# Reordering of the query blocks (1, 2, 3, 0) through attention, output projection and FFN, with the projection schedule moved to match and the last score-maximum transposes deferred into the joint loop

A Trainium2 kernel in Tile, reviewed for correctness before it was run.

## The reference

~~~python
import numpy as np
import jax
import jax.numpy as jnp
def _softmax(x, axis=-1):
    return jax.nn.softmax(x, axis=axis)
def _gelu(x):
    return jax.nn.gelu(x, approximate=True)
def _silu(x):
    return jax.nn.silu(x)
def _sigmoid(x):
    return jax.nn.sigmoid(x)
def _layernorm(x, axis=-1, eps=1e-05):
    m = jnp.mean(x, axis=axis, keepdims=True)
    v = jnp.var(x, axis=axis, keepdims=True)
    return (x - m) / jnp.sqrt(v + eps)
def _scatter_add(tgt, idx, src, axis=0):
    return tgt.at[idx].add(src)
def _segment_sum(src, seg, n):
    return jax.ops.segment_sum(src, seg, n)
kernel_name = 'mk_prb_d1_jaxref_r4_515a58'
def setup_inputs(seed: int=0):
    np.random.seed(seed)
    _w = jnp.asarray
    def _L0_attn_setup():
        import jax, jax.numpy as jnp
        import numpy as np
        E2M1_GRID = jnp.array([0.0, 0.5, 1.0, 1.5, 2.0, 3.0, 4.0, 6.0], dtype=jnp.float32)
        E2M1_MIDS = (E2M1_GRID[1:] + E2M1_GRID[:-1]) / 2.0
        FP4_MAX = 6.0
        FP8_E4M3_MAX = 448.0
        def nvfp4_quant_dequant(w):
            O, I = w.shape
            w16 = w.reshape(O, I // 128, 8, 16)
            amax128 = jnp.max(jnp.abs(w16), axis=(-2, -1))
            outer = amax128 / (FP4_MAX * FP8_E4M3_MAX)
            outer = jnp.where(outer > 0, outer, 1.0)
            amax16 = jnp.max(jnp.abs(w16), axis=-1)
            inner = amax16 / FP4_MAX / outer[..., None]
            inner = inner.astype(jnp.float8_e4m3fn).astype(jnp.float32)
            scale = outer[..., None] * inner
            safe = jnp.where(scale > 0, scale, 1.0)[..., None]
            code = w16 / safe
            a = jnp.abs(code)
            idx = jnp.searchsorted(E2M1_MIDS, a)
            q = E2M1_GRID[idx] * jnp.sign(code)
            return (q * scale[..., None]).reshape(O, I)
        key = jax.random.key(seed)
        k0, k1, k2 = jax.random.split(key, 3)
        B, S, H = (2, 512, 512)
        hidden_states = jax.random.normal(k0, (B, S, H), dtype=jnp.float32)
        w_qkv = jax.random.normal(k1, (3 * H, H), dtype=jnp.float32) * 0.023
        w_o = jax.random.normal(k2, (H, H), dtype=jnp.float32) * 0.023
        w_qkv = nvfp4_quant_dequant(w_qkv)
        w_o = nvfp4_quant_dequant(w_o)
        return {'hidden_states': hidden_states, 'w_qkv': w_qkv, 'w_o': w_o}
    _L0_attn_in = _L0_attn_setup()
    def _L0_ffn_setup():
        import jax, jax.numpy as jnp
        import numpy as np
        BLOCK_SIZE = 32
        HIDDEN_SIZE = 512
        MLP_DIM = 4096
        NVFP4_LUT = jnp.array([0.0, 0.5, 1.0, 1.5, 2.0, 3.0, 4.0, 6.0, 0.0, -0.5, -1.0, -1.5, -2.0, -3.0, -4.0, -6.0], dtype=jnp.float32)
        def dequant_nvfp4(W_packed, scales, block=BLOCK_SIZE):
            N = W_packed.shape[0]
            low = W_packed & 15
            high = W_packed >> 4 & 15
            idx = jnp.stack([low, high], axis=-1).reshape(N, -1)
            vals = NVFP4_LUT[idx]
            K = vals.shape[1]
            vals = vals.reshape(N, K // block, block) * scales[:, :, None]
            return vals.reshape(N, K)
        key = jax.random.key(seed)
        ks = jax.random.split(key, 7)
        x = jax.random.normal(ks[0], (4, 32, HIDDEN_SIZE), dtype=jnp.float32)
        gate_W_packed = jax.random.randint(ks[1], (MLP_DIM, HIDDEN_SIZE // 2), 0, 64, dtype=jnp.int32)
        gate_scales = jax.random.uniform(ks[2], (MLP_DIM, HIDDEN_SIZE // BLOCK_SIZE), dtype=jnp.float32) * 0.1 + 0.001
        up_W_packed = jax.random.randint(ks[3], (MLP_DIM, HIDDEN_SIZE // 2), 0, 64, dtype=jnp.int32)
        up_scales = jax.random.uniform(ks[4], (MLP_DIM, HIDDEN_SIZE // BLOCK_SIZE), dtype=jnp.float32) * 0.1 + 0.001
        down_W_packed = jax.random.randint(ks[5], (HIDDEN_SIZE, MLP_DIM // 2), 0, 64, dtype=jnp.int32)
        down_scales = jax.random.uniform(ks[6], (HIDDEN_SIZE, MLP_DIM // BLOCK_SIZE), dtype=jnp.float32) * 0.1 + 0.001
        return {'x': x, 'gate_W_packed': gate_W_packed, 'gate_scales': gate_scales, 'up_W_packed': up_W_packed, 'up_scales': up_scales, 'down_W_packed': down_W_packed, 'down_scales': down_scales}
    _L0_ffn_in = _L0_ffn_setup()
    _d = {'L0_attn_hidden_states': _L0_attn_in['hidden_states'], 'L0_attn_w_qkv': _L0_attn_in['w_qkv'], 'L0_attn_w_o': _L0_attn_in['w_o'], 'L0_ffn_gate_W_packed': _L0_ffn_in['gate_W_packed'], 'L0_ffn_gate_scales': _L0_ffn_in['gate_scales'], 'L0_ffn_up_W_packed': _L0_ffn_in['up_W_packed'], 'L0_ffn_up_scales': _L0_ffn_in['up_scales'], 'L0_ffn_down_W_packed': _L0_ffn_in['down_W_packed'], 'L0_ffn_down_scales': _L0_ffn_in['down_scales']}
    _x0 = _d['L0_attn_hidden_states']
    _d['L0_attn_hidden_states'] = jax.random.normal(jax.random.fold_in(jax.random.key(seed), 1), (1, 2048, 512), dtype=_x0.dtype)
    del _x0
    return _d
def reference(L0_attn_hidden_states, L0_attn_w_qkv, L0_attn_w_o, L0_ffn_gate_W_packed, L0_ffn_gate_scales, L0_ffn_up_W_packed, L0_ffn_up_scales, L0_ffn_down_W_packed, L0_ffn_down_scales):
    def _L0_attn_ref(hidden_states, w_qkv, w_o):
        import jax, jax.numpy as jnp
        import numpy as np
        E2M1_GRID = jnp.array([0.0, 0.5, 1.0, 1.5, 2.0, 3.0, 4.0, 6.0], dtype=jnp.float32)
        E2M1_MIDS = (E2M1_GRID[1:] + E2M1_GRID[:-1]) / 2.0
        FP4_MAX = 6.0
        FP8_E4M3_MAX = 448.0
        def nvfp4_quant_dequant(w):
            O, I = w.shape
            w16 = w.reshape(O, I // 128, 8, 16)
            amax128 = jnp.max(jnp.abs(w16), axis=(-2, -1))
            outer = amax128 / (FP4_MAX * FP8_E4M3_MAX)
            outer = jnp.where(outer > 0, outer, 1.0)
            amax16 = jnp.max(jnp.abs(w16), axis=-1)
            inner = amax16 / FP4_MAX / outer[..., None]
            inner = inner.astype(jnp.float8_e4m3fn).astype(jnp.float32)
            scale = outer[..., None] * inner
            safe = jnp.where(scale > 0, scale, 1.0)[..., None]
            code = w16 / safe
            a = jnp.abs(code)
            idx = jnp.searchsorted(E2M1_MIDS, a)
            q = E2M1_GRID[idx] * jnp.sign(code)
            return (q * scale[..., None]).reshape(O, I)
        B, S, H = hidden_states.shape
        num_heads = 16
        head_dim = H // num_heads
        qkv = jnp.einsum('bsh,oh->bso', hidden_states, w_qkv)
        qkv = qkv.reshape(B, S, 3, num_heads, head_dim)
        qkv = jnp.transpose(qkv, (2, 0, 3, 1, 4))
        q, k, v = (qkv[0], qkv[1], qkv[2])
        scale = 1.0 / jnp.sqrt(jnp.float32(head_dim))
        scores = jnp.einsum('bhqd,bhkd->bhqk', q, k) * scale
        causal = jnp.tril(jnp.ones((S, S), dtype=bool))
        scores = jnp.where(causal, scores, jnp.finfo(scores.dtype).min)
        probs = jax.nn.softmax(scores, axis=-1)
        attn = jnp.einsum('bhqk,bhkd->bhqd', probs, v)
        attn = jnp.transpose(attn, (0, 2, 1, 3)).reshape(B, S, H)
        return jnp.einsum('bsh,oh->bso', attn, w_o)
    def _L0_ffn_ref(x, gate_W_packed, gate_scales, up_W_packed, up_scales, down_W_packed, down_scales):
        import jax, jax.numpy as jnp
        import numpy as np
        BLOCK_SIZE = 32
        HIDDEN_SIZE = 512
        MLP_DIM = 4096
        NVFP4_LUT = jnp.array([0.0, 0.5, 1.0, 1.5, 2.0, 3.0, 4.0, 6.0, 0.0, -0.5, -1.0, -1.5, -2.0, -3.0, -4.0, -6.0], dtype=jnp.float32)
        def dequant_nvfp4(W_packed, scales, block=BLOCK_SIZE):
            N = W_packed.shape[0]
            low = W_packed & 15
            high = W_packed >> 4 & 15
            idx = jnp.stack([low, high], axis=-1).reshape(N, -1)
            vals = NVFP4_LUT[idx]
            K = vals.shape[1]
            vals = vals.reshape(N, K // block, block) * scales[:, :, None]
            return vals.reshape(N, K)
        B, S, H = x.shape
        xt = x.reshape(B * S, H)
        Wg = dequant_nvfp4(gate_W_packed, gate_scales)
        Wu = dequant_nvfp4(up_W_packed, up_scales)
        Wd = dequant_nvfp4(down_W_packed, down_scales)
        gate = jnp.einsum('th,nh->tn', xt, Wg)
        up = jnp.einsum('th,nh->tn', xt, Wu)
        gelu = jnp.tanh(0.7978845608028654 * (gate + 0.044715 * gate ** 3)) * gate * 0.5 + gate * 0.5
        inter = gelu * up
        out = jnp.einsum('tn,hn->th', inter, Wd)
        return out.reshape(B, S, H)
    x = L0_attn_hidden_states
    xn = _layernorm(x, axis=-1)
    x = x + _L0_attn_ref(xn, L0_attn_w_qkv, L0_attn_w_o) + _L0_ffn_ref(xn, L0_ffn_gate_W_packed, L0_ffn_gate_scales, L0_ffn_up_W_packed, L0_ffn_up_scales, L0_ffn_down_W_packed, L0_ffn_down_scales)
    return x
_drawn_inputs = setup_inputs
def setup_inputs(seed=0):
    import zlib
    import numpy as np
    out = dict(_drawn_inputs(seed))
    spreads = {}
    factors = {'L0_attn_w_qkv': 8.0, 'L0_attn_w_o': 8.0}
    for name, (base, spread) in spreads.items():
        noise = np.random.default_rng([zlib.crc32(name.encode()), seed]).standard_normal(out[name].shape)
        drawn = base * np.exp(spread * noise) if base else spread * noise
        out[name] = jnp.asarray(drawn.astype(out[name].dtype))
    for name, factor in factors.items():
        out[name] = (out[name] * factor).astype(out[name].dtype)
    return out
~~~

## The kernel before

This version passed the check below.

~~~python
import math
from contextlib import ExitStack
import concourse.bass as bass
import concourse.tile as tile
from concourse import mybir
from concourse._compat import with_exitstack
from concourse.masks import make_causal_mask, make_identity
F16 = mybir.dt.float16
BF16 = mybir.dt.bfloat16
F32 = mybir.dt.float32
F32R = mybir.dt.float32r
I32 = mybir.dt.int32
AF = mybir.ActivationFunctionType
ALU = mybir.AluOpType
AX = mybir.AxisListType
PSUM = bass.MemoryType.PSUM
P = 128
S = 2048
H = 512
HEADS = 16
D = H // HEADS
NT = S // P
TB = 512
NTB = S // TB
NK = H // P
NOG = H // P
NP = HEADS // 2
FF = 4096
GN = 512
NG = FF // GN
NC = GN // P
EPS = 1e-5
MASKED = -3.0e38
SPLIT = 2.0**-12
HIGH = 0xFFFFF000 - (1 << 32)
TRUE = 2.0**14
HIGH_SCALE = (1.0 + SPLIT) * TRUE
MIXED_SCALE = -TRUE / SPLIT
STEPS = NTB * (NTB + 1) * 2
@with_exitstack
def block_kernel(
    ctx: ExitStack,
    tc: tile.TileContext,
    x: bass.AP,
    w_qk: bass.AP,
    w_v: bass.AP,
    w_o: bass.AP,
    packed: bass.AP,
    scales: bass.AP,
    out: bass.AP,
):
    nc = tc.nc
    const = ctx.enter_context(tc.tile_pool(name="const", bufs=1))
    ident = const.tile([P, P], F32, tag="ident", name="ident")
    make_identity(nc, ident)
    mask_qk = const.tile([P, TB], F32, tag="mask_qk", name="mask_qk")
    nc.vector.memset(mask_qk[:, : TB - P], 0.0)
    make_causal_mask(nc, mask_qk[:, TB - P :], mask_val=MASKED)
    ident_h = const.tile([P, P], BF16, tag="ident_h", name="ident_h")
    nc.vector.tensor_copy(ident_h, ident)
    ones_h = const.tile([P, P], BF16, tag="ones_h", name="ones_h")
    nc.vector.memset(ones_h, 1.0)
    ones = const.tile([P, D], F32, tag="ones", name="ones")
    nc.vector.memset(ones, 1.0)
    late = ctx.enter_context(tc.tile_pool(name="late", bufs=1, side="right"))
    aT = [
        [late.tile([P, TB], F32, tag=f"aT{og}_{b}", name=f"aT{og}_{b}") for b in range(NTB)]
        for og in range(NOG)
    ]
    norm_stack = ExitStack()
    norm = norm_stack.enter_context(tc.tile_pool(name="norm", bufs=1, side="right"))
    xnT = [norm.tile([P, NK, TB], F32, tag=f"xnT{b}", name=f"xnT{b}") for b in range(NTB)]
    with (
        tc.manual_schedule(),
        tc.tile_pool(name="small", bufs=4) as small,
        tc.tile_pool(name="wa", bufs=2) as wa,
        tc.tile_pool(name="vals", bufs=1) as vals,
        tc.tile_pool(name="qk", bufs=10) as qkp,
        tc.tile_pool(name="tops", bufs=6) as topsp,
        tc.tile_pool(name="neg", bufs=8) as negp,
        tc.tile_pool(name="probs", bufs=4) as probs,
        tc.tile_pool(name="sums", bufs=5) as sump,
        tc.tile_pool(name="clip", bufs=2) as clipp,
        tc.tile_pool(name="ps_s", bufs=3, space=PSUM) as ps_s,
        tc.tile_pool(name="ps_t", bufs=3, space=PSUM) as ps_t,
        tc.tile_pool(name="ps_m", bufs=1, space=PSUM) as ps_m,
    ):
        turn = [0]
        def spare(dtype, name):
            i = (turn[0] + 1) % 2
            return ps_m.tile([P, TB], dtype, tag=f"m{i}", name=name)
        v = [vals.tile([P, 4, H], F32, tag=f"v{b}", name=f"v{b}") for b in range(NTB)]
        parts = [vals.tile([P, 4, P], BF16, tag=f"parts{i}", name=f"parts{i}") for i in range(4)]
        for i in range(4):
            nc.gpsimd.memset(parts[i], 0.0)
        def load_qk(og):
            w = wa.tile([P, NK, 2, P], F32, tag="wqk", name=f"wqk{og}")
            nc.sync.dma_start(out=w, in_=w_qk[og].rearrange("p (k a o) -> p k a o", k=NK, a=2))
            return w
        qT, kT = {}, {}
        def project(og, b, which):
            for _ in project_halves(og, b, which):
                pass
        def project_halves(og, b, which):
            w = wqk[og]
            ps = spare(F32, f"ps_qk{og}_{b}_{which}")
            for k in range(NK):
                nc.tensor.matmul(
                    ps,
                    lhsT=w[:, k, which, :],
                    rhs=xnT[b][:, k, :],
                    start=(k == 0),
                    stop=(k == NK - 1),
                )
                if k == 1:
                    yield
            t = qkp.tile([P, TB], F32, tag=f"qk{which}", name=f"qk{which}_{og}_{b}")
            (qT, kT)[which][og, b] = t
            if which == 0:
                nc.scalar.activation(t, ps, AF.Copy, scale=1.0 / math.sqrt(D))
            else:
                nc.scalar.copy(t, ps)
            yield
        units, steps = [], []
        for qb in range(NTB):
            units += [(qb, i, c) for i in range(4) for c in range(qb)]
            units += [(qb, i, qb) for i in reversed(range(4))]
            steps += [(qb, kt) for kt in range(4 * qb + 4)]
        left = {(p, qb): 4 * (qb + 1) for p in range(NP) for qb in range(NTB)}
        tops, negs = {}, {}
        def rows_of(p, h):
            j = 2 * (p % 2) + h
            return slice(D * j, D * (j + 1))
        def tile_of(pool, name):
            return pool.tile([P, TB], F32, tag="s" if pool is ps_s else "t", name=name)
        def score_rows(p, n, pool):
            qb, i, c = units[n]
            w = TB if c < qb else (i + 1) * P
            tiles = []
            for h in range(2):
                rows = rows_of(p, h)
                ps = tile_of(pool, f"ps_s{p}_{n}_{h}")
                nc.tensor.matmul(
                    ps[:, :w],
                    lhsT=qT[p // 2, qb][rows, i * P : (i + 1) * P],
                    rhs=kT[p // 2, c][rows, :w],
                    start=True,
                    stop=True,
                )
                tiles.append(ps)
            return tiles
        def maxima(p, n, tiles):
            qb, i, c = units[n]
            if (p, qb) not in tops:
                tops[p, qb] = topsp.tile([P, 4, 2, NTB], F32, tag="tops", name=f"tops{p}_{qb}")
            w = TB if c < qb else (i + 1) * P
            for h, ps in enumerate(tiles):
                top = tops[p, qb][:, i, h, c : c + 1]
                if c == qb:
                    nc.vector.tensor_tensor_reduce(
                        ps[:, :w], ps[:, :w], mask_qk[:, TB - w :], 1.0, MASKED,
                        ALU.add, ALU.max, top,
                    )
                else:
                    nc.vector.tensor_reduce(top, ps[:, :w], AX.X, ALU.max)
            left[p, qb] -= 1
            if left[p, qb] == 0:
                split(p, qb)
        due, tick = [], [0]
        def split(p, qb):
            negm = negp.tile([P, 4, 2], F32, tag="negm", name=f"negm{p}_{qb}")
            nc.vector.tensor_reduce(
                negm, tops[p, qb][:, :, :, : qb + 1], AX.X, ALU.max, negate=True
            )
            buf = parts[2 * (p % 2) + qb % 2]
            part = buf.rearrange("p i (h w) -> p i h w", h=4)[:, :, 2 * (p % 2) : 2 * (p % 2) + 2]
            for j in range(3):
                nc.gpsimd.tensor_copy(part[:, :, :, j], negm)
                if j < 2:
                    nc.gpsimd.tensor_tensor(negm, negm, part[:, :, :, j], ALU.subtract)
            due.append((tick[0] + 4, p, qb, buf))
        def rows_from_parts():
            _, p, qb, buf = due.pop(0)
            og, half = p // 2, slice(64 * (p % 2), 64 * (p % 2 + 1))
            if p < 2:
                pt = ps_t.tile([P, TB], BF16, tag="t", name=f"pm{p}_{qb}")
            else:
                pt = spare(BF16, f"pm{p}_{qb}")
            for i in range(4):
                nc.tensor.transpose(pt[:, i * P : (i + 1) * P], buf[:, i, :], ident_h)
            if (og, qb) not in negs:
                negs[og, qb] = negp.tile([P, TB], BF16, tag="neg", name=f"neg{og}_{qb}")
            nc.scalar.copy(negs[og, qb][half], pt[half])
        def rows_when_due():
            if due and tick[0] >= due[0][0]:
                rows_from_parts()
            tick[0] += 1
        def score_cols(p, n, pool):
            qb, kt = steps[n]
            c0 = max(0, kt - 4 * qb) * P
            tiles = []
            for h in range(2):
                first = rows_of(p, h).start
                rows = slice(first, first + 3)
                ps = tile_of(pool, f"ps_t{p}_{n}_{h}")
                nc.tensor.matmul(
                    ps[:, c0:],
                    lhsT=ones_h[rows, :],
                    rhs=negs[p // 2, qb][rows, c0:],
                    start=True,
                    stop=False,
                )
                tiles.append(ps)
            return tiles
        def add_scores(p, n, tiles):
            qb, kt = steps[n]
            c0 = max(0, kt - 4 * qb) * P
            for h, ps in enumerate(tiles):
                rows = rows_of(p, h)
                nc.tensor.matmul(
                    ps[:, c0:],
                    lhsT=kT[p // 2, kt // 4][rows, (kt % 4) * P : (kt % 4 + 1) * P],
                    rhs=qT[p // 2, qb][rows, c0:],
                    start=False,
                    stop=True,
                )
        def exponentials(p, n, tiles):
            qb, kt = steps[n]
            c0 = max(0, kt - 4 * qb) * P
            prob = probs.tile([P, 2, TB], F32, tag="prob", name=f"prob{p}_{n}")
            if kt < 4 * qb:
                for h, ps in enumerate(tiles):
                    nc.scalar.activation(prob[:, h, :], ps, AF.Exp)
                return prob
            clip = clipp.tile([P, 2, P], F32, tag="clip", name=f"clip{p}_{n}")
            for h, ps in enumerate(tiles):
                nc.scalar.activation(clip[:, h], ps[:, c0 : c0 + P], AF.Relu, scale=-1.0)
                if c0 + P < TB:
                    nc.scalar.activation(prob[:, h, c0 + P :], ps[:, c0 + P :], AF.Exp)
            diag = prob[:, :, c0 : c0 + P]
            nc.scalar.activation(diag, clip, AF.Exp, scale=-1.0)
            nc.gpsimd.affine_select(
                out=diag,
                in_=diag,
                compare_op=ALU.is_ge,
                fill=0.0,
                base=0,
                pattern=[[0, 2], [1, P]],
                channel_multiplier=-1,
            )
            return prob
        avs, sums = {}, {}
        def attend(p, n, prob):
            qb, kt = steps[n]
            if kt == 0:
                turn[0] = (NTB * p + qb) % 2 if p < NP - 2 else p % 2
                avs[p, qb] = ps_m.tile([P, TB], F32, tag=f"m{turn[0]}", name=f"av{p}_{qb}")
            av = avs[p, qb]
            c0 = max(0, kt - 4 * qb) * P
            for h in range(4):
                head = 2 * p + h % 2
                nc.tensor.matmul(
                    av[D * h : D * (h + 1), c0:],
                    lhsT=v[kt // 4][:, kt % 4, D * head : D * (head + 1)] if h < 2 else ones,
                    rhs=prob[:, h % 2, c0:],
                    start=(kt == 0),
                    stop=(kt == 4 * qb + 3),
                )
            if kt == 4 * qb + 3:
                full.append((p, qb))
        full, invert = [], []
        def keep_attention():
            p, qb = full.pop(0)
            av = avs[p, qb]
            og, half = p // 2, slice(64 * (p % 2), 64 * (p % 2 + 1))
            if p % 2 == 0:
                sums[og, qb] = sump.tile([P, TB], F32, tag="sums", name=f"sums{og}_{qb}")
            nc.scalar.copy(aT[og][qb][half], av[:64])
            nc.vector.tensor_copy(sums[og, qb][half], av[64:])
            if p % 2 == 1:
                invert.extend((og, qb, i) for i in range(4))
        def normalize_attention():
            og, qb, i = invert.pop(0)
            part = sums[og, qb][:, i * P : (i + 1) * P]
            nc.vector.reciprocal(part, part)
            dst = aT[og][qb][:, i * P : (i + 1) * P]
            nc.gpsimd.tensor_tensor(dst, dst, part, ALU.mult)
        wqk = {0: None}
        with (
            tc.tile_pool(name="x", bufs=1) as xp,
            tc.tile_pool(name="xn", bufs=2) as xnp,
        ):
            xs = []
            for t in range(NT):
                xt = xp.tile([P, H], F32, tag=f"x{t % 8}", name=f"x{t}")
                nc.sync.dma_start(out=xt, in_=x[t * P : (t + 1) * P, :])
                xs.append(xt)
                if t == 3:
                    wqk[0] = load_qk(0)
                    wv = xp.tile([P, NK, H], F32, tag="wv", name="wv")
                    nc.sync.dma_start(out=wv, in_=w_v.rearrange("p (k o) -> p k o", k=NK))
            wqk[1] = load_qk(1)
            mvs, rstds = {}, {}
            def statistics(b, first=0, n=4):
                key = f"{b}_{first}"
                mv = small.tile([P, n, 2], F32, tag="mv", name=f"mv{key}")
                for i in range(n):
                    st = small.tile([P, 6], F32, tag="st", name=f"st{key}_{i}")
                    nc.vector.bn_stats(st, xs[4 * b + first + i])
                    nc.vector.bn_aggr(mv[:, i, :], st)
                ve = small.tile([P, n], F32, tag="ve", name=f"ve{key}")
                nc.vector.tensor_scalar(ve, mv[:, :, 1], EPS, None, ALU.add)
                sd = small.tile([P, n], F32, tag="sd", name=f"sd{key}")
                nc.scalar.activation(sd, ve, AF.Sqrt)
                q = small.tile([P, n], F32, tag="q", name=f"q{key}")
                nc.vector.reciprocal(q, sd)
                nc.vector.tensor_tensor(q, q, ve, ALU.mult)
                nc.vector.tensor_tensor(q, q, sd, ALU.add)
                nc.vector.tensor_scalar(q, q, 0.5, None, ALU.mult)
                rstd = small.tile([P, n], F32, tag="rstd", name=f"rstd{key}")
                nc.vector.reciprocal(rstd, q)
                for i in range(n):
                    mvs[b, first + i], rstds[b, first + i] = mv[:, i, 0:1], rstd[:, i : i + 1]
            xns = {}
            def normalize(b, i):
                xn = xnp.tile([P, NK, 8, 16], F32, tag="xn", name=f"xn{b}_{i}")
                nc.vector.tensor_scalar(
                    xn,
                    xs[4 * b + i].rearrange("p (b r k) -> p k r b", b=16, r=8),
                    mvs[b, i],
                    rstds[b, i],
                    ALU.subtract,
                    ALU.mult,
                )
                xns[b, i] = xn
            def flip(b, i):
                bank = i % 2 if b == 0 else b < 3
                pt = ps_m.tile([P, TB], F32, tag=f"m{int(bank)}", name=f"ptx{b}_{i}")
                xn = xns.pop((b, i))
                for k in range(NK):
                    nc.tensor.transpose(
                        pt[:, k * P : (k + 1) * P], xn[:, k].rearrange("p r b -> p (r b)"), ident
                    )
                nc.scalar.copy(
                    xnT[b][:, :, i * P : (i + 1) * P],
                    pt.rearrange("p (k t) -> p k t", k=NK),
                )
            def value_halves(t):
                ps = ps_m.tile([P, H], F32, tag="m0", name=f"ps_v{t}")
                for k in range(NK):
                    nc.tensor.matmul(
                        ps,
                        lhsT=xnT[t // 4][:, k, (t % 4) * P : (t % 4 + 1) * P],
                        rhs=wv[:, k, :],
                        start=(k == 0),
                        stop=(k == NK - 1),
                    )
                    if k == 1:
                        yield
                nc.scalar.copy(v[t // 4][:, t % 4, :], ps)
                yield
            for i in range(4):
                if i % 2 == 0:
                    statistics(0, i, 2)
                normalize(0, i)
                flip(0, i)
            later = [(1, b, which) for b in range(NTB) for which in range(2)]
            n = 0
            for b in range(NTB):
                if b + 1 < NTB:
                    statistics(b + 1)
                    normalize(b + 1, 0)
                project(0, b, 0)
                project(0, b, 1)
                for i in range(4):
                    if b + 1 < NTB:
                        flip(b + 1, i)
                    full_width = [value_halves(4 * b + i)] * 2
                    if b >= 2:
                        full_width += [project_halves(*later.pop(0))] * 2
                    for j in range(b + 1):
                        rows_when_due()
                        tiles = [score_rows(0, n, ps_s), score_rows(1, n, ps_t)]
                        for p in range(2):
                            maxima(p, n, tiles[p])
                        if j == 0 and i < 3 and b + 1 < NTB:
                            normalize(b + 1, i + 1)
                        n += 1
                        for _ in range(-(-len(full_width) // (b + 1 - j))):
                            next(full_width.pop(0))
        places = (70, 72, 74, 76, 9, 10, 18, 20)
        pending, waiting = [], False
        for m in range((NP - 2) * STEPS):
            p, n = divmod(m, STEPS)
            ahead = p + 3 if p % 2 == 0 else p + 1
            og, own = p // 2, m % (2 * STEPS)
            rows_when_due()
            ps = score_cols(p, n, ps_t)
            ps_max = score_rows(ahead, n, ps_s)
            add_scores(p, n, ps)
            if len(pending) == 2:
                attend(*pending.pop(0))
            prob = exponentials(p, n, ps)
            maxima(ahead, n, ps_max)
            if waiting:
                keep_attention()
            waiting = bool(full)
            pending.append((p, n, prob))
            qb, kt = steps[n]
            if invert and kt < 4 * qb:
                normalize_attention()
            if own in places:
                i = places.index(own)
                ahead_og = og + 2 if i < 4 else og + 1
                if (i < 4 or og > 0) and ahead_og < NOG:
                    project(ahead_og, i // 2, i % 2)
            if og + 2 < NOG and own == 20:
                wqk[og + 2] = load_qk(og + 2)
        while due:
            rows_from_parts()
        for n in range(STEPS):
            two = [score_cols(NP - 2, n, ps_t), score_cols(NP - 1, n, ps_s)]
            for i in range(2):
                add_scores(NP - 2 + i, n, two[i])
            for _ in range(2):
                attend(*pending.pop(0))
            for i in range(2):
                pending.append((NP - 2 + i, n, exponentials(NP - 2 + i, n, two[i])))
            while full:
                keep_attention()
            if invert:
                normalize_attention()
        while pending:
            attend(*pending.pop(0))
        while full:
            keep_attention()
        while invert:
            normalize_attention()
    lmp = ctx.enter_context(tc.tile_pool(name="lm", bufs=1, reuse_waits="tile"))
    accp = ctx.enter_context(tc.tile_pool(name="acc", bufs=1, reuse_waits="tile"))
    wdp = ctx.enter_context(tc.tile_pool(name="wd", bufs=2, reuse_waits="tile"))
    stage = ctx.enter_context(tc.tile_pool(name="stage", bufs=3, reuse_waits="tile"))
    tp = ctx.enter_context(tc.tile_pool(name="deq", bufs=2, reuse_waits="tile"))
    gup = ctx.enter_context(tc.tile_pool(name="gu", bufs=4, reuse_waits="tile"))
    ps_f = ctx.enter_context(tc.tile_pool(name="ps_f", bufs=8, space=PSUM))
    def bank(name):
        return ps_f.tile([P, TB], F32, tag="f", name=name)
    W = 2 * P
    def load_words(g, m, j):
        words = packed[g].rearrange("p (m c n) -> p m c n", m=3, c=2)[:, m]
        scale = scales[g].rearrange("b (m n) -> b m n", m=3)[:, m]
        pk = stage.tile([P, W], I32, tag="pk", name=f"pk{g}_{m}_{j}")
        if m < 2:
            cols = slice(j * P, (j + 1) * P)
            nc.sync.dma_start(out=pk.rearrange("p (c n) -> p c n", c=2), in_=words[:, :, cols])
        else:
            cols = slice((j % 2) * W, (j % 2 + 1) * W)
            nc.sync.dma_start(out=pk, in_=words[:, j // 2, cols])
        n = cols.stop - cols.start
        sc = stage.tile([P, W], F32, tag="sc", name=f"sc{g}_{m}_{j}")
        for r in range(8):
            nc.sync.dma_start(out=sc[16 * r : 16 * (r + 1), :n], in_=scale[:, cols])
        return pk, sc
    gu, wd = {}, {}
    def piece(g, m, j, staged):
        key = f"{g}_{m}_{j}"
        pk, sc = staged
        code = tp.tile([P, W], I32, tag="code", name=f"code{key}")
        nc.vector.tensor_scalar(code, pk, 0xFF, None, ALU.bitwise_and)
        yield 0.29
        spread = tp.tile([P, W], I32, tag="spread", name=f"spread{key}")
        nc.vector.scalar_tensor_tensor(
            spread, code, 12, code, ALU.logical_shift_left, ALU.bitwise_or
        )
        yield 0.43
        y = tp.tile([P, W], I32, tag="code", name=f"y{key}")
        nc.vector.tensor_scalar(
            y, spread, 9, 0x0E000E00, ALU.logical_shift_left, ALU.bitwise_and
        )
        yield 0.29
        nc.vector.tensor_scalar(
            spread, spread, 12, 0x80008000 - (1 << 32), ALU.logical_shift_left, ALU.bitwise_and
        )
        yield 0.29
        mag = tp.tile([P, W], I32, tag="mag", name=f"mag{key}")
        mag16 = mag.bitcast(F16)
        nc.vector.tensor_tensor(mag, y, spread, ALU.bitwise_or)
        if m == 2:
            cols = slice((j % 2) * W, (j % 2 + 1) * W)
            for nib in range(2):
                c = 2 * (j // 2) + nib
                if (g, c) not in wd:
                    wd[g, c] = wdp.tile([P, H], F32, tag=f"wd{nib}", name=f"wd{g}_{c}")
                codes = mag16.rearrange("p (n nib) -> p nib n", nib=2)[:, nib]
                nc.gpsimd.tensor_tensor(wd[g, c][:, cols], codes, sc, ALU.mult)
            yield 0.43
            return
        w = tp.tile([P, NK, P], F32, tag="w", name=f"w{key}")
        for c in range(2):
            nc.gpsimd.tensor_tensor(
                w[:, 2 * c : 2 * c + 2],
                mag16.rearrange("p (c n nib) -> p c nib n", c=2, nib=2)[:, c],
                sc[:, :P].unsqueeze(1).to_broadcast([P, 2, P]),
                ALU.mult,
            )
        yield 0.43
        yield None
        parts = gup.tile([P, 3, NK, P], F32R, tag="gu", name=f"gu{key}")
        high = tp.tile([P, NK, P], F32, tag="high", name=f"high{key}")
        nc.vector.tensor_scalar(high.bitcast(I32), w.bitcast(I32), HIGH, None, ALU.bitwise_and)
        nc.gpsimd.tensor_tensor(parts[:, 1], w, high, ALU.subtract)
        nc.scalar.activation(parts[:, 2], high, AF.Copy, scale=SPLIT)
        nc.scalar.copy(parts[:, 0], high)
        nc.gpsimd.tensor_tensor(
            parts[:, 2], parts[:, 2].bitcast(F32), parts[:, 1].bitcast(F32), ALU.subtract
        )
        gu[g, m, j] = parts
        yield 0.43
    pieces = [(0, 0, 0), (0, 1, 0), (0, 2, 0)]
    for g in range(NG):
        for j in range(0, NC, 2):
            pieces += [(g, 0, j + 1), (g, 1, j + 1), (g, 2, j + 1)]
            h, i = (g, j + 2) if j + 2 < NC else (g + 1, 0)
            if h < NG:
                pieces += [(h, 0, i), (h, 1, i), (h, 2, i)]
    staged = []
    def fetch():
        if pieces:
            staged.append((pieces[0], load_words(*pieces.pop(0))))
    def weights():
        rest, made = None, 0
        while True:
            if made < limit[0]:
                key, words = staged.pop(0)
                ops = piece(*key, words)
                for i, cost in enumerate(ops):
                    if cost is None:
                        break
                    yield cost
                    if i == 3 and rest is not None:
                        yield from rest
                        rest = None
                fetch()
                made += 1
                if key[1] < 2:
                    rest = ops
            else:
                if rest is not None:
                    yield from rest
                    rest = None
                yield None
    work = weights()
    budget, limit = [0.0], [3]
    def advance(us):
        budget[0] = min(budget[0] + us, us + 0.3)
        while budget[0] > 0:
            cost = next(work)
            if cost is None:
                return
            budget[0] -= cost
    def need(made):
        while not made():
            assert next(work) is not None
    lm = [lmp.tile([P, 2, NK, TB], F32R, tag=f"lm{b}", name=f"lm{b}") for b in range(NTB)]
    xh = {}
    def end(rest):
        if rest is not None:
            for _ in rest:
                pass
    def token_rest(b, k):
        x, low, mixed = xnT[b][:, k], lm[b][:, 0, k], lm[b][:, 1, k]
        high = tp.tile([P, TB], F32, tag="high", name=f"highx{b}_{k}")
        nc.vector.tensor_scalar(high.bitcast(I32), x.bitcast(I32), HIGH, None, ALU.bitwise_and)
        nc.gpsimd.tensor_tensor(low, x, high, ALU.subtract)
        yield
        nc.vector.scalar_tensor_tensor(
            mixed, high, SPLIT, low.bitcast(F32), ALU.mult, ALU.subtract
        )
        nc.scalar.activation(low, low.bitcast(F32), AF.Copy, scale=1.0 / SPLIT)
    def token_high(b, k):
        xh[b, k] = late.tile([P, TB], F32R, tag=f"aT{k}_{b}", name=f"xh{b}_{k}")
        nc.vector.scalar_tensor_tensor(
            xh[b, k], lm[b][:, 0, k].bitcast(F32), -SPLIT, xnT[b][:, k], ALU.mult, ALU.add
        )
    with tc.manual_schedule():
        wo = []
        for og in range(0, NOG, 2):
            t = gup.tile([P, 3, NK, P], F32, tag="gu", name=f"wo{og}")
            for i in range(2):
                wo.append(t[:, i].rearrange("p k o -> p (k o)"))
                nc.sync.dma_start(out=wo[og + i], in_=w_o[og + i])
        acc = [accp.tile([P, H], F32, tag=f"acc{t}", name=f"acc{t}") for t in range(NT)]
        for t in range(NT):
            nc.sync.dma_start(out=acc[t], in_=x[t * P : (t + 1) * P, :])
            if t in (1, 2, 3):
                fetch()
        tokens = None
        for t in range(NT):
            po = bank(f"po{t}")
            for og in range(NOG):
                nc.tensor.matmul(
                    po,
                    lhsT=aT[og][t // 4][:, (t % 4) * P : (t % 4 + 1) * P],
                    rhs=wo[og],
                    start=(og == 0),
                    stop=(og == NOG - 1),
                )
            nc.vector.tensor_tensor(acc[t], acc[t], po, ALU.add)
            end(tokens)
            tokens = token_rest(t // 4, t % 4)
            next(tokens)
            if t >= 4:
                token_high(t // 4 - 1, t % 4)
            if t >= 3:
                advance(0.9)
        need(lambda: (0, 0, 0) in gu and (0, 1, 0) in gu)
        end(tokens)
        for k in range(NK):
            token_high(NTB - 1, k)
        norm_stack.close()
        ip = ctx.enter_context(
            tc.tile_pool(name="inter", bufs=10, side="right", reuse_waits="tile")
        )
        ep = ctx.enter_context(tc.tile_pool(name="elem", bufs=2, side="right", reuse_waits="tile"))
        def combine(ps, dst, name):
            t = ep.tile([P, TB], F32, tag="t", name=f"t{name}")
            nc.scalar.activation(t, ps[0], AF.Copy, scale=HIGH_SCALE)
            nc.vector.scalar_tensor_tensor(dst, ps[1], MIXED_SCALE, t, ALU.mult, ALU.add)
        def products(g, m, j, b):
            ps = [bank(f"gu{g}_{m}_{j}_{b}_{i}") for i in range(2)]
            parts = gu[g, m, j]
            for k in range(NK):
                for dst, i, mov, start, stop in (
                    (ps[0], 0, xh[b, k], k == 0, False),
                    (ps[0], 1, lm[b][:, 0, k], False, k == NK - 1),
                    (ps[1], 2, lm[b][:, 1, k], k == 0, k == NK - 1),
                ):
                    nc.tensor.matmul(dst, lhsT=parts[:, i, k], rhs=mov, start=start, stop=stop)
            return ps
        inters = {}
        def gate_and_up(g, j, b):
            name = f"{g}_{j}_{b}"
            need(lambda: (g, 0, j) in gu and (g, 1, j) in gu)
            ps = products(g, 0, j, b)
            down()
            gate = ep.tile([P, TB], F32, tag="gate", name=f"gate{name}")
            combine(ps, gate, f"g{name}")
            nc.scalar.activation(gate, gate, AF.Gelu_apprx_tanh)
            advance(0.5)
            add()
            ps = products(g, 1, j, b)
            down()
            advance(0.8)
            inter = ip.tile([P, TB], F32, tag="inter", name=f"inter{name}")
            combine(ps, inter, f"u{name}")
            nc.vector.tensor_tensor(inter, gate, inter, ALU.mult)
            inters[g, j, b] = inter
            if j % 2 == 1:
                downs.extend((g, j, 4 * b + i) for i in range(4))
            add()
            advance(1.4)
        downs, adds = [], []
        def down():
            if not downs:
                return
            g, j, t = downs.pop(0)
            po = bank(f"pd{g}_{j}_{t}")
            for c in (j - 1, j):
                nc.tensor.matmul(
                    po,
                    lhsT=inters[g, c, t // 4][:, (t % 4) * P : (t % 4 + 1) * P],
                    rhs=wd[g, c],
                    start=(c == j - 1),
                    stop=(c == j),
                )
            adds.append((g, j, t, po))
        def add():
            if not adds:
                return
            g, j, t, po = adds.pop(0)
            nc.vector.scalar_tensor_tensor(acc[t], po, TRUE, acc[t], ALU.mult, ALU.add)
            if (g, j) == (NG - 1, NC - 1):
                nc.sync.dma_start(out=out[t * P : (t + 1) * P, :], in_=acc[t])
        for g in range(NG):
            for j in range(NC):
                for b in range(NTB):
                    limit[0] = min(3 * (NC * g + j + 2), 3 * NC * NG)
                    gate_and_up(g, j, b)
        while downs:
            down()
            add()
def _arranged(a):
    import numpy as np
    x = np.asarray(a["L0_attn_hidden_states"]).reshape(S, H)
    w = np.asarray(a["L0_attn_w_qkv"])
    w_qk = w[: 2 * H].reshape(2, NOG, P, 16, 8, 4)
    w_qk = w_qk.transpose(1, 4, 3, 5, 0, 2).reshape(NOG, P, NK * 2 * P)
    w_v = w[2 * H :].reshape(H, 16, 8, 4).transpose(2, 1, 3, 0).reshape(P, NK * H)
    w_o = np.asarray(a["L0_attn_w_o"]).T.reshape(NOG, P, H)
    def wide(w):
        w = np.asarray(w).reshape(NG, 16, 8, 4, 16, 8, 2)
        return w.transpose(0, 5, 4, 6, 3, 2, 1).reshape(NG, P, 2 * GN)
    def wide_scales(s):
        return np.asarray(s).reshape(NG, 16, 8, 4, 16).transpose(0, 4, 3, 2, 1).reshape(NG, 16, GN)
    wd = np.asarray(a["L0_ffn_down_W_packed"]).reshape(H, NG, 16, 8, 2)
    wd = wd.transpose(1, 3, 2, 4, 0).reshape(NG, P, 2 * H)
    sd = np.asarray(a["L0_ffn_down_scales"]).reshape(H, NG, 16).transpose(1, 2, 0)
    packed = np.concatenate(
        [wide(a["L0_ffn_gate_W_packed"]), wide(a["L0_ffn_up_W_packed"]), wd], axis=2
    )
    scales = np.concatenate(
        [wide_scales(a["L0_ffn_gate_scales"]), wide_scales(a["L0_ffn_up_scales"]), sd], axis=2
    )
    named = {
        "x": x, "w_qk": w_qk, "w_v": w_v, "w_o": w_o, "packed": packed, "scales": scales
    }
    return {n: np.ascontiguousarray(v) for n, v in named.items()}
def kernel(**inputs):
    import concourse.bacc as bacc
    from concourse.bass_utils import run_bass_kernel_spmd
    arrays = _arranged(inputs)
    nc = bacc.Bacc("TRN2", target_bir_lowering=False, num_devices=1, dynamic_dma_scratch_size=1024)
    args = [
        nc.dram_tensor(n, v.shape, mybir.dt.from_np(v.dtype), kind="ExternalInput").ap()
        for n, v in arrays.items()
    ]
    out = nc.dram_tensor("out", (S, H), F32, kind="ExternalOutput").ap()
    with tile.TileContext(nc) as tc:
        block_kernel(tc, *args, out)
    r = run_bass_kernel_spmd(nc, [arrays], core_ids=[0])
    return r.results[0]["out"].reshape(1, S, H)
~~~

## The change

The change visits the four 512-query blocks in the order 1, 2, 3, 0 instead of 0 to 3, so that the short, purely diagonal block comes last and each phase starts with full-width work. The q/k projections of the next head groups move to new steps, so that each tile is ready shortly before its first use in the new order. The final maxima of pair 6 are transposed inside the joint loop, in a spare score bank, rather than all at once before it. The output projection and the FFN follow the same block order, so the block whose attention finishes first is consumed first.

~~~diff
--- before.py
+++ after.py
@@ -35,8 +35,9 @@
 HIGH = 0xFFFFF000 - (1 << 32)
 TRUE = 2.0**14
 HIGH_SCALE = (1.0 + SPLIT) * TRUE
 MIXED_SCALE = -TRUE / SPLIT
+ORDER = (1, 2, 3, 0)
 STEPS = NTB * (NTB + 1) * 2
 @with_exitstack
 def block_kernel(
     ctx: ExitStack,
@@ -120,10 +121,11 @@
                 nc.scalar.activation(t, ps, AF.Copy, scale=1.0 / math.sqrt(D))
             else:
                 nc.scalar.copy(t, ps)
             yield
-        units, steps = [], []
-        for qb in range(NTB):
+        units, steps, first = [], [], {}
+        for qb in ORDER:
+            first[qb] = len(units)
             units += [(qb, i, c) for i in range(4) for c in range(qb)]
             units += [(qb, i, qb) for i in reversed(range(4))]
             steps += [(qb, kt) for kt in range(4 * qb + 4)]
         left = {(p, qb): 4 * (qb + 1) for p in range(NP) for qb in range(NTB)}
@@ -178,23 +180,23 @@
                 nc.gpsimd.tensor_copy(part[:, :, :, j], negm)
                 if j < 2:
                     nc.gpsimd.tensor_tensor(negm, negm, part[:, :, :, j], ALU.subtract)
             due.append((tick[0] + 4, p, qb, buf))
-        def rows_from_parts():
+        def rows_from_parts(joint):
             _, p, qb, buf = due.pop(0)
             og, half = p // 2, slice(64 * (p % 2), 64 * (p % 2 + 1))
-            if p < 2:
+            if p < 2 or joint:
                 pt = ps_t.tile([P, TB], BF16, tag="t", name=f"pm{p}_{qb}")
             else:
                 pt = spare(BF16, f"pm{p}_{qb}")
             for i in range(4):
                 nc.tensor.transpose(pt[:, i * P : (i + 1) * P], buf[:, i, :], ident_h)
             if (og, qb) not in negs:
                 negs[og, qb] = negp.tile([P, TB], BF16, tag="neg", name=f"neg{og}_{qb}")
             nc.scalar.copy(negs[og, qb][half], pt[half])
-        def rows_when_due():
+        def rows_when_due(joint=False):
             if due and tick[0] >= due[0][0]:
-                rows_from_parts()
+                rows_from_parts(joint)
             tick[0] += 1
         def score_cols(p, n, pool):
             qb, kt = steps[n]
             c0 = max(0, kt - 4 * qb) * P
@@ -364,10 +366,10 @@
                     statistics(0, i, 2)
                 normalize(0, i)
                 flip(0, i)
             later = [(1, b, which) for b in range(NTB) for which in range(2)]
-            n = 0
             for b in range(NTB):
+                n = first[b]
                 if b + 1 < NTB:
                     statistics(b + 1)
                     normalize(b + 1, 0)
                 project(0, b, 0)
@@ -387,9 +389,10 @@
                             normalize(b + 1, i + 1)
                         n += 1
                         for _ in range(-(-len(full_width) // (b + 1 - j))):
                             next(full_width.pop(0))
-        places = (70, 72, 74, 76, 9, 10, 18, 20)
+        places = {66: (0, 1), 68: (1, 1), 70: (1, 0)}
+        places_own = {5: (2, 1), 6: (2, 0), 14: (3, 1), 16: (3, 0), 26: (0, 0)}
         pending, waiting = [], False
         for m in range((NP - 2) * STEPS):
             p, n = divmod(m, STEPS)
             ahead = p + 3 if p % 2 == 0 else p + 1
@@ -408,18 +411,16 @@
             pending.append((p, n, prob))
             qb, kt = steps[n]
             if invert and kt < 4 * qb:
                 normalize_attention()
-            if own in places:
-                i = places.index(own)
-                ahead_og = og + 2 if i < 4 else og + 1
-                if (i < 4 or og > 0) and ahead_og < NOG:
-                    project(ahead_og, i // 2, i % 2)
+            if own in places and og + 2 < NOG:
+                project(og + 2, *places[own])
+            if own in places_own and og > 0 and og + 1 < NOG:
+                project(og + 1, *places_own[own])
             if og + 2 < NOG and own == 20:
                 wqk[og + 2] = load_qk(og + 2)
-        while due:
-            rows_from_parts()
         for n in range(STEPS):
+            rows_when_due(joint=True)
             two = [score_cols(NP - 2, n, ps_t), score_cols(NP - 1, n, ps_s)]
             for i in range(2):
                 add_scores(NP - 2 + i, n, two[i])
             for _ in range(2):
@@ -589,14 +590,15 @@
             for i in range(2):
                 wo.append(t[:, i].rearrange("p k o -> p (k o)"))
                 nc.sync.dma_start(out=wo[og + i], in_=w_o[og + i])
         acc = [accp.tile([P, H], F32, tag=f"acc{t}", name=f"acc{t}") for t in range(NT)]
-        for t in range(NT):
+        order = [4 * b + i for b in ORDER for i in range(4)]
+        for n, t in enumerate(order):
             nc.sync.dma_start(out=acc[t], in_=x[t * P : (t + 1) * P, :])
-            if t in (1, 2, 3):
+            if n in (1, 2, 3):
                 fetch()
         tokens = None
-        for t in range(NT):
+        for n, t in enumerate(order):
             po = bank(f"po{t}")
             for og in range(NOG):
                 nc.tensor.matmul(
                     po,
@@ -608,16 +610,16 @@
             nc.vector.tensor_tensor(acc[t], acc[t], po, ALU.add)
             end(tokens)
             tokens = token_rest(t // 4, t % 4)
             next(tokens)
-            if t >= 4:
-                token_high(t // 4 - 1, t % 4)
-            if t >= 3:
+            if n >= 4:
+                token_high(ORDER[n // 4 - 1], n % 4)
+            if n >= 3:
                 advance(0.9)
         need(lambda: (0, 0, 0) in gu and (0, 1, 0) in gu)
         end(tokens)
         for k in range(NK):
-            token_high(NTB - 1, k)
+            token_high(ORDER[-1], k)
         norm_stack.close()
         ip = ctx.enter_context(
             tc.tile_pool(name="inter", bufs=10, side="right", reuse_waits="tile")
         )
@@ -682,9 +684,9 @@
             if (g, j) == (NG - 1, NC - 1):
                 nc.sync.dma_start(out=out[t * P : (t + 1) * P, :], in_=acc[t])
         for g in range(NG):
             for j in range(NC):
-                for b in range(NTB):
+                for b in ORDER:
                     limit[0] = min(3 * (NC * g + j + 2), 3 * NC * NG)
                     gate_and_up(g, j, b)
         while downs:
             down()
~~~

## The check

The check is the build for the chip, then a run in the instruction-level simulator with its race detector on. The run must end, and the outputs must be finite and agree with the reference within bounds. The ways it can end:

A. it passes
B. a data race: two accesses to the same memory (SBUF, PSUM or DRAM) that nothing orders, a PSUM bank conflict among them
C. a semaphore race: a wait that different increments can meet, or an increment or clear that is not ordered with a wait and can change what the wait sees
D. deadlock or hang: instructions wait on each other for ever, whether the build finds the cycle, the simulator stops, or the run times out
E. NaN or inf turns up in an output or on the way
F. wrong values: finite, but they differ from the reference by more than the check allows
G. a read of memory that was never written or still holds another tile's data, or an access out of bounds
H. the build refuses the kernel: no space, an operand or instruction that the hardware rules do not allow, or a check of the builder such as low-precision accumulation
I. the chip stops the program with an error

## The review, before the run

**Indices.** `first` becomes {1: 0, 2: 8, 3: 20, 0: 36}. Each block still owns 4(qb+1) units and as many steps. The prologue still runs b = 0..3 with `n = first[b]`, so it covers all 40 units once and `left` reaches zero once per (p, qb). The name `first` is local in `score_cols` and a parameter in `statistics`, so neither shadows wrongly.

**Projections before use.** For group og+1:
- kT0, kT1 and qT1 are made at own 66, 68 and 70 of the group before. They are needed from own 0, 4 and 0.
- kT2 is made at 5 (needed at 16) and qT2 at 6 (needed at 8).
- kT3 is made at 14 (needed at 32), qT3 at 16 (needed at 20) and qT0 at 26 (needed at 36).

All eight are made once each for groups 2 and 3. The `wqk[3]` load at own 20 of og 1 takes the slot of the finished `wqk[1]`. `wqk[2]` therefore survives to its last use at own 26.

**`qk` slots, 10 per tag.** Eight q and eight k tiles are live when the main loop starts. By own 68 there are at most ten k tiles, and kT[og,1] was last read at n=27. This is the least trusted place. kT[og,0] is now read until n=39, because block 0 comes last. A strict rotation would give kT[3,1] the slot of kT[1,0] while that is still needed. Slots come from a free pool at first write, and kT[0,*] has long been released, so a slot exists.

**Banks m0/m1.** `turn[0]` follows qb % 2, giving 1, 0, 1, 0, which still alternates across pairs.
- The last attend of a block at iteration M is followed by `keep_attention` at M+1.
- Transposes run at pair offsets 12, 24, 40 and 44. The previous accumulators are kept at 10, 22, 38 and 42, so the spare bank is free each time.
- Projections come at the end of an iteration, after the keep.
- In the joint loop both banks hold accumulators, so `joint` puts `pt` in `ps_t`. That pool has three slots and the scores take two.

**Due queue and `parts`.** A split at iteration m is transposed at m+5.
- (6,3) splits at p=5, n=35, is transposed at joint n=0, and is needed at n=20.
- (6,0) splits at n=39, is transposed at joint n=4, and is needed at n=36. Nothing is left in `due`.
- (0,3) and (1,3) from the prologue are transposed at m=4 and 5, before their n=20 use in pairs 0 and 1.
- `parts[3]` is rewritten by (3,1) at m=7, after (1,3) was read at m=5. Later splits alternate qb parity, so no buffer is overwritten unread.

**`negs`, 8 slots.** Group og+2 first writes at n=12 of the next group, when all tiles of og are dead.

**`sums`, 5 slots.** `kt < 4 * qb` is never true in block 0, so normalization pauses there. Block 3's pieces run at n=0..3 of the next pair and block 0's at n=8..11. The next group's first `sums` tile comes at n=10, with one old tile live. The joint loop drains one piece per step and the tail drains the rest.

**Accumulation starts.** In `attend`, kt=0 has c0=0 for every block, block 0 included. The start matmul therefore covers all columns of its quadrant.

**Output projection.** `token_high(ORDER[n // 4 - 1], n % 4)` takes the `aT` slots of the previous block, after its four `po` groups. Its `token_rest` has ended by then: k=3 ends at n=4, before the first call. The tail handles `ORDER[-1]`, and `norm_stack.close()` follows every `xnT` read.

**FFN.** Renaming b consistently leaves the lifetimes of `inter`, `wd` and `downs` unchanged. xh[1] is ready first.

**Numerics.** Order within a block is unchanged, so every sum is the same as before.

Chances: A 88, B 2, C 1, D 4, E 1, F 2, G 1, H 1, I 0.

Forecast: A

## The result

The version passed the check. It also gave the right result on a Trainium2 chip.

## An earlier try

An earlier version of this change deadlocked:

~~~text
DeadlockException: Deadlock detected!
Tile pm6_0_6957 (needed by I-6958, InstMatmult from kernel.py::192) is waiting for a slot of tag 'm0' of pool 'ps_m' (bufs=1); all of that tag's slots are held by av6_1_6883.
If the tiles on a line above must be live at the same time, raise bufs= for their tag or give some of them another tag.
  line 730, in kernel: with tile.TileContext(nc) as tc:
~~~

From that version to this one:

~~~diff
--- before.py
+++ after.py
@@ -181,10 +181,10 @@
                 if j < 2:
                     nc.gpsimd.tensor_tensor(negm, negm, part[:, :, :, j], ALU.subtract)
             due.append((tick[0] + 4, p, qb, buf))
-        def rows_from_parts():
+        def rows_from_parts(joint):
             _, p, qb, buf = due.pop(0)
             og, half = p // 2, slice(64 * (p % 2), 64 * (p % 2 + 1))
-            if p < 2:
+            if p < 2 or joint:
                 pt = ps_t.tile([P, TB], BF16, tag="t", name=f"pm{p}_{qb}")
             else:
                 pt = spare(BF16, f"pm{p}_{qb}")
@@ -193,9 +193,9 @@
             if (og, qb) not in negs:
                 negs[og, qb] = negp.tile([P, TB], BF16, tag="neg", name=f"neg{og}_{qb}")
             nc.scalar.copy(negs[og, qb][half], pt[half])
-        def rows_when_due():
+        def rows_when_due(joint=False):
             if due and tick[0] >= due[0][0]:
-                rows_from_parts()
+                rows_from_parts(joint)
             tick[0] += 1
         def score_cols(p, n, pool):
             qb, kt = steps[n]
@@ -419,7 +419,7 @@
             if og + 2 < NOG and own == 20:
                 wqk[og + 2] = load_qk(og + 2)
         for n in range(STEPS):
-            rows_when_due()
+            rows_when_due(joint=True)
             two = [score_cols(NP - 2, n, ps_t), score_cols(NP - 1, n, ps_s)]
             for i in range(2):
                 add_scores(NP - 2 + i, n, two[i])
~~~

## Why

**Evidence.** The build, the simulator with its race detector, and a Trainium2 run all gave the right result. The earlier try differs only in where the late score-maximum transposes get their PSUM bank, so it decides that point. The other places rest on counts that agree with the pass; no run shows them altered alone.

**The late transposes, where the earlier try stopped.**
- `split(6, 0)` runs at p=5, n=39, which is m=239. `rows_when_due` has already incremented `tick` in that trip, so `due.append((tick[0] + 4, p, qb, buf))` comes due five trips later, at m=244. That is joint step 4.
- The joint loop attends one step late. Step 1 issues `attend` for (6, 0) and (7, 0) with kt=0 and qb=1.
- For p=6 and 7, `turn[0]` is `p % 2`. So `av6_1` takes m0, `av7_1` takes m1, and `turn[0]` is left at 1.
- Block 1 has eight steps, so both tiles are held until `keep_attention` at joint step 8.
- In the earlier try, `spare` at step 4 computed `i = (turn[0] + 1) % 2`, which is 0, and asked for m0.

In code order, the holder `av6_1` is first written at step 1. The waiter's transpose comes at the head of step 4. The remaining accumulations come later in step 4 and at steps 5 to 8, and the reads that free `av6_1` come at step 8. The transpose waits for a release that stands behind it, and the message names exactly `pm6_0`, `m0` and `av6_1`. Nothing in the data makes `av6_1` need `pm6_0`. The cycle comes from the order in which instructions are issued under `tc.manual_schedule()`.

`pm6_3` is due at joint step 0, before either joint accumulator exists. Its spare bank was m1, freed when `av5_3` was kept at p=5, n=38. This fits a message that names only `pm6_0`.

**The new bank.** `if p < 2 or joint:` sends the tile to `ps_t`, which has three slots. The newest score tiles ahead of it are the two of the previous step, and their `exponentials` are issued earlier in code. For their slots, the next score tiles wait only for those reads and for the copy `nc.scalar.copy(negs[og, qb][half], pt[half])`, also earlier. No wait points forward. The before version already used this path in the main loop, for (0,3) and (1,3) at m=4 and 5. A separate tag was not open: 3 + 3 + 2 banks fill all eight.

**The q/k slots.** At own 68 of og=1 the live k tiles are kT[1,0], kT[1,2], kT[1,3], four of group 2 and two of group 3. That is nine of ten. kT[1,1] was last read at own 67. In order of first write, kT[3,1] is the fourteenth k tile and kT[1,0] the fourth. A fixed rotation of ten would pair them although kT[1,0] is read until own 79. The pass fits slots given from whatever is free.

**Prologue indices.** `n = first[b]` gives 36, 0, 8, 20 for b = 0..3. Keeping the old running `n` from 0 would make b=0 ask for block 1's units before its `qT` exists (not run).

**Other spare banks.** Outside the joint loop, `turn[0]` follows qb % 2, so 1, 0, 1, 0 alternates across pairs. Accumulators are kept at offsets 10, 22, 38 and 42, and transposes come at 12, 24, 40 and 44.

**Not settled.** Whether fewer `qk`, `sums` or `neg` slots would still build was not run. No timing is shown.

## On a chip

A simulator pass cannot by itself show what the chip does when two engines meet in one PSUM bank and quadrant: the Trainium skill's page "PSUM — Partial Sum Buffer" says the hardware does not arbitrate and raises an error. In `keep_attention` ScalarE reads `av[:64]` and VectorE reads `av[64:]`, which are different quadrants, and that page reports such pairs as clean. Here the chip run also gave the right result.

## The review in hindsight

The forecast was right. The deciding step was "In the joint loop both banks hold accumulators, so `joint` puts `pt` in `ps_t`", which is what the earlier try's deadlock confirms. The timing behind it was correct too: (6,0) at joint n=4 and (6,3) at joint n=0.

One closing was thinner than the conclusion needed. "That pool has three slots and the scores take two" does not follow the previous step's two tiles, which may still be held when `pt` is first written. What closes it is that their `exponentials` stand earlier in code.

The `qk` slots were named as least trusted, while the earlier try broke at the spare accumulator bank. The qk argument itself was sound, including the rotation conflict between kT[3,1] and kT[1,0]. Its "at most ten" is a loose bound; the count at own 68 is nine.

## What to carry to other kernels

When work is moved from before a loop into it, list which buffers the loop holds at the exact trip where the moved work now runs. A "spare" computed from a toggle over two banks is spare only while at most one accumulator is live in them; with two live it names a held bank. For each new tile, check that whatever frees its slot stands earlier in code than its first write, since under a manual schedule a release further down can deadlock the build. When the visiting order of blocks changes, recount last reads, because the tile that used to die first may now die last.
